# A change to a kernel

A Trainium2 kernel in raw Bass. Each change is traced through the code before it is run; then its result is given, and at the end why.

## The inputs

From the reference program:

~~~python
kernel_name = 'mk_gnn_resnorm_d4_gnn_r16_839b92'
~~~

The reference program's inputs, by name, type and shape:

~~~text
x: float32 [6250, 256]
src: int32 [106250]
dst: int32 [106250]
edge_weight: float32 [106250]
L0_gnn_w_self: float32 [256, 256]
L0_gnn_w_neigh: float32 [256, 256]
L1_gnn_W1: float32 [3, 256, 256]
L1_gnn_b1: float32 [3, 256]
L1_gnn_W2: float32 [3, 256, 256]
L1_gnn_b2: float32 [3, 256]
L1_gnn_eps: float32 [3]
L1_gnn_gamma: float32 [3, 256]
L1_gnn_beta: float32 [3, 256]
L2_gnn_W_gc: float32 [256, 256]
L2_gnn_b_gc: float32 [256]
L2_gnn_W_res: float32 [256, 256]
L2_gnn_b_res: float32 [256]
L2_gnn_Wg: float32 [256, 64]
L2_gnn_bg: float32 [64]
L2_gnn_w1: float32 [64, 256, 512]
L2_gnn_b1: float32 [64, 512]
L2_gnn_w2: float32 [64, 512, 256]
L2_gnn_b2: float32 [64, 256]
L2_gnn_gamma: float32 [256]
L2_gnn_beta: float32 [256]
L3_gnn_weight: float32 [256, 256]
L3_gnn_learnable_diag: float32 [256]
L3_gnn_bias: float32 [256]
~~~

## The kernel

This version passes the check below. Parts that the changes do not touch are left out, as marked.

~~~python
import itertools
import concourse.bass as bass
from concourse import mybir
from contextlib import ExitStack
N = 6250
E = 106250
D = 256
P = 128
NT = -(-N // P)
LAST = N - (NT - 1) * P
NPAD = NT * P
QT = 4
# ... lines 13 to 16 left out
HALF = 6
ROUND = 2 * HALF
ER = -(-EC // (2 * ROUND)) * 2
NCH = (-(-((E + (P - 1) * NT) // P) // HALF) | 1) * HALF
NH = NCH // HALF
NR = (NH + 1) // 2
EW = NCH
REC_ROWS = NCH * P + P * EW
PASSES = 6
# ... lines 26 to 37 left out
def general(nc, ctx, a, out, PS):
# ... lines 39 to 48 left out
    def dram(name, shape, dt=f32):
        return nc.dram_tensor(f"general_{name}", shape, dt, kind="Internal").ap()
# ... lines 51 to 64 left out
    B1C = sb("B1C", 2)
# ... lines 66 to 92 left out
    def bank(b, w=512, off=0):
        return PS[:, b * 512 + off:b * 512 + off + w]
# ... lines 95 to 139 left out
    s_m1 = sem("hidden_ready")
# ... lines 141 to 212 left out
    class Steps:
        def __init__(self, e, s):
            self.e, self.s, self.at, self.n, self.alone = e, s, 0, 0, False
        def link(self, ins):
            ins.then_inc(self.s, 1)
            self.at = self.at + 1
            self.n += 1
            wait(self.e, self.s, self.at) if self.alone else self.e.wait_ge(self.s, self.at)
            self.alone = False
        def count(self, ins):
            ins.then_inc(self.s, 1)
            self.at = self.at + 1
            self.n += 1
# ... lines 226 to 235 left out
        last = NT - (NQ - 1) * QT
# ... lines 237 to 266 left out
    def wmat(m, k):
        return WA[:, (m * 2 + k) * D:(m * 2 + k + 1) * D]
# ... lines 269 to 302 left out
        mm = nc.tensor.matmul
# ... lines 304 to 362 left out
        fn = nc.scalar.activation
# ... lines 364 to 382 left out
        for q, nt, _ in groups(act):
# ... lines 384 to 389 left out
        for q, nt, _ in groups(act):
# ... lines 391 to 472 left out
        for q, nt, _ in groups(dve):
# ... lines 474 to 482 left out
        for q, nt, _ in groups(dve, V, 6):
# ... lines 484 to 694 left out
        mm = nc.tensor.matmul
# ... lines 696 to 817 left out
    def general_act(act):
        S = Steps(act, s_act)
        fn = nc.scalar.activation
# ... lines 821 to 854 left out
        def normalise(key, q, nt, dst, second=0):
# ... lines 856 to 863 left out
        def early(k, q, nt, nxt):
# ... lines 865 to 931 left out
    def general_dve(dve):
        V = Steps(dve, s_dve)
# ... lines 934 to 1041 left out
        def add_half(k, i, h, more=True):
# ... lines 1043 to 1046 left out
            for j, t in enumerate(at_tile):
# ... lines 1048 to 1051 left out
                slot = h * HALF + j
# ... lines 1053 to 1067 left out
        def statistics(key, q, nt, second=0):
# ... lines 1069 to 1167 left out
WT = 18
# ... lines 1169 to 1173 left out
GC = 3
GT = WT // GC
SLOTS = 9
MORE = 3
RING = (SLOTS + MORE) // GC
RS = D + 4
CW = 3 * WT
STORED = 24
DENSE = [t for t in range(NT - 2) if t * STORED // (NT - 2) != (t + 1) * STORED // (NT - 2)]
# ... lines 1183 to 1203 stand in the diff
QB = [NT * n // QN for n in range(QN + 1)]
HEAD = QB[QA]
# ... lines 1206 to 1210 left out
XB = sorted({b for a, e in zip(QB, QB[1:]) for b in (a, (a + e + 1) // 2)} | {NT})
XN = len(XB) - 1
XA = 3
XW = max(b - a for a, b in zip(XB, XB[1:])) * P
RP = 2 * D
HST = RP + 2
PL = NT * HST
HNB = 3
# ... lines 1219 to 1221 left out
BIN = 64
BC = 26
STOREB = 21
# ... lines 1225 to 1257 stand in the diff
    assert len({e for e, *_ in ends}) == NT
    return sorted(ends)
SEQ = [_sequence(k) for k in range(PASSES)]
PLACE = [{tile: p for p, (_, tile, _, _) in enumerate(seq)} for seq in SEQ]
EVENTS = [{} for _ in range(PASSES)]
for _k in range(PASSES):
    for _p, (_e, _t, _, _) in enumerate(SEQ[_k]):
# ... lines 1265 to 1275 left out
REBUILD = [{} for _ in range(PASSES + 1)]
for _k in range(1, 5):
# ... lines 1278 to 1284 stand in the diff
LN_BN = 5 * NT
# ... lines 1286 to 1292 left out
assert max(COUNT_AT) < GROUPS[2]
# ... lines 1294 to 1302 stand in the diff
    f32r, u8 = mybir.dt.float32r, mybir.dt.uint8
# ... lines 1304 to 1306 left out
    with ctx:
# ... lines 1308 to 1320 left out
        def dram(name, shape, dt=f32):
            return nc.dram_tensor(name, shape, dt, kind="Internal").ap()
        frows = dram("edge_rows", (3, FLEN), i32)
        b5_dram = dram("bins_by_source", (P, 2 * NT * BC))
        tables = {0: a["x"], 5: dram("table5", (NPAD, D))}
# ... lines 1326 to 1332 stand in the diff
        ACC, Hb, X = (HH[:, n * NT * D:(n + 1) * NT * D] for n in range(3))
# ... lines 1334 to 1339 left out
        BB = -(-(WIDE_AT + XA * XW) // 8) * 8
# ... lines 1341 to 1350 left out
        TZT = sb("TZT", 2 * D)
        TM1 = sb("TM1", D)
# ... lines 1353 to 1355 left out
        B1C = sb("B1C", 2)
# ... lines 1357 to 1407 left out
        s_un = sem("bins_unpacked")
# ... lines 1409 to 1414 left out
        s_bd = sem("block_counts_moves_and_one_hots_built")
        s_bp = sem("block_ranks_begun_and_lanes_moved")
        s_oxs = sem("source_lane_one_hots_built")
        s_oxd = sem("target_lane_one_hots_built")
        s_bb = sem("block_banks_done")
        s_be = sem("block_banks_copied")
# ... lines 1421 to 1427 left out
        s_as = [sem(f"dense_tile{j}_stored") for j in range(2)]
        s_al = [sem(f"dense_part{j}_loaded") for j in range(QA)]
        s_ax = sem("dense_parts_widened")
        s_dq = sem("dense_parts_done")
# ... lines 1432 to 1444 left out
        s_m1 = sem("hidden_ready")
# ... lines 1446 to 1494 left out
        def bank(b, w=512, off=0):
            return PS[:, b * 512 + off:b * 512 + off + w]
# ... lines 1497 to 1516 left out
        HB = BB + 2 * NT * BC + 8 * WT + 3 * WT + 5 * WT // 2 + 2 * NT * (WT + 1) + 2 * NT + WT * BC * 5 // 2 + 8 * BC
# ... lines 1518 to 1520 left out
        spot, limit = [0], [PL]
        def scratch(cols, dt=f32):
            v = HH[:, spot[0]:spot[0] + cols]
            spot[0] += cols
            assert spot[0] <= limit[0]
            return v.bitcast(dt) if dt != f32 else v
        iota1 = scratch(2 * P)
        iota1b = scratch(P, bf16)
        UP = scratch(2)
        WXS = [scratch(2 * P) for _ in range(OWN)]
        WXD = [scratch(4 * P) for _ in range(OWN)]
        AW32 = [scratch(4 * P) for _ in range(OWN)]
        RAW5 = [scratch(2 * BC) for _ in range(2)]
        BINS5 = [scratch(4 * BC).rearrange("p (f c) -> p f c", f=4) for _ in range(2)]
        UNI = [scratch(BC, i32) for _ in range(3)]
        assert spot[0] <= NT * D
        OXS = [scratch(P, bf16) for _ in range(OXN)]
        OXD = [scratch(2 * P, bf16) for _ in range(OXN)]
        AST = [scratch(BC * P // 2, u8) for _ in range(2)]
# ... lines 1540 to 1545 stand in the diff
        BS = [scratch(WT), scratch(WT), bank(7, WT, 256)] + [scratch(WT) for _ in range(6)]
        BSI = [scratch(WT, i32) for _ in range(3)]
# ... lines 1548 to 1564 left out
        BINS = [scratch(4 * BC).rearrange("p (f c) -> p f c", f=4) for _ in range(2)]
# ... lines 1566 to 1591 left out
        spot[0], limit[0] = BB, AB_AT - 5 * D
# ... lines 1593 to 1617 left out
        spot[0] = 0
# ... lines 1619 to 1640 left out
            def link(self, ins):
                ins.then_inc(self.s, 1)
                self.at = self.at + 1
                self.n += 1
                wait(self.e, self.s, self.at) if self.alone else self.e.wait_ge(self.s, self.at)
                self.alone = False
# ... lines 1647 to 1678 left out
        def wmat(m, k):
            return WA[:, (m * 2 + k) * D:(m * 2 + k + 1) * D]
# ... lines 1681 to 1685 left out
        def slot_count(k, n, slot):
            return 16 * (n // RING + 1) + (16 * len(range(slot, 2 * NT, 8)) if k == 5 and slot < 8 else 0)
        def combine_count(n):
            return 16 * (len(range(n % 8 // GC, GBASE[5], RING)) + n // 8 + 1)
# ... lines 1690 to 1696 stand in the diff
        def operands_before(k, t):
# ... lines 1698 to 1706 left out
        def wait_planes(e, m, at=range(HNB)):
            for j in at:
                late = sum(by_pool(n) for n in range(j, m, HNB))
                early = len(range(j, m, HNB)) - late
                if early:
                    e.wait_ge(s_pl[j], 16 * early)
# ... lines 1713 to 1716 left out
        def hid(k, q):
            return (k - 1) * NT + q
# ... lines 1719 to 1727 left out
            return OHS[s][:, t * NE:(t + w) * NE]
# ... lines 1729 to 1735 stand in the diff
                more_made = min(made + PAIRS, known)
                if step == g:
                    return range(made, more_made)
                made = more_made
            return range(made, 2 * NT) if g >= STEPS[4] else range(0)
# ... lines 1741 to 1747 stand in the diff
                return bank(sums_bank(v), w), s_wq, NB * (v + 1)
            return bank((sparse_before(k) + i) % 2, w), s_prod, group(k, i * GT + GT - 1) + 1
        def tile_at(k, p):
# ... lines 1751 to 1758 stand in the diff
            return [(u, g - BUILD_AT[u]) for u, (of, _) in enumerate(BUILT) if of == k and 0 <= g - BUILD_AT[u] <= LASTB[k]]
        def weighted(u):
            return SUMMED.index(BUILT[u]) if BUILT[u] in SUMMED else None
        def pair_at(u, pos):
            own = BUILT[u][1] // 4
            return ([m for m in range(NB - 1) if m != own] + [NB - 1, own])[pos]
# ... lines 1765 to 1771 stand in the diff
            return 4 + (2 * ((NB * u + pos) % 2) if BUILT[u][0] == 5 else 0)
        def sums_bank(v):
# ... lines 1774 to 1779 stand in the diff
            return [b for b in range(4 * m, 4 * m + 4) if b < NT]
# ... lines 1781 to 1787 stand in the diff
        def rows_needed(k, r):
# ... lines 1789 to 1805 left out
        def _(sp):
# ... lines 1807 to 1818 left out
            def weights(k):
# ... lines 1820 to 1822 left out
                def vector(slot, src):
                    sp.dma_start(row(slot), src.partition_broadcast(P)).then_inc(s_w, 16)
# ... lines 1825 to 1859 left out
                    sp.dma_start(X0[0:LAST, (NT - 1) * D:NT * D], a["x"][(NT - 1) * P:N, :]).then_inc(s_x, 16)
# ... lines 1861 to 1866 stand in the diff
                m = new_row(k, p)
# ... lines 1868 to 1895 left out
            def widened_of(q):
# ... lines 1897 to 1906 stand in the diff
                if r == 0 and k == 1:
                    for j in range(2):
                        sp.wait_ge(s_as[j], 16 * len(range(j, ND, 2)))
# ... lines 1910 to 1916 stand in the diff
                        sp.wait_ge(s_u, nth(0, max(PLACE[0][q] for q in over)) + 1)
# ... lines 1918 to 1922 left out
            for k in range(5):
                if k in (1, 2, 3):
                    wait_planes(sp, k * NT)
# ... lines 1926 to 1938 stand in the diff
                        for q in range(QA):
                            load_quarter(k + 1, q)
                    for of, q in REFILL.get((k, g), []):
                        load_quarter(of, q)
                    if k == 0:
# ... lines 1944 to 1949 stand in the diff
                        if name == "X":
# ... lines 1951 to 2000 left out
            sp.wait_ge(s_cmp, len(SPARSE[5]))
# ... lines 2002 to 2014 left out
# ... lines 2015 to 2021 stand in the diff
# ... lines 2022 to 2035 left out
        def _(pool):
# ... lines 2037 to 2052 left out
            def gather(k, g):
# ... lines 2054 to 2059 left out
                for j in range(GC):
                    c = g % GT * GC + j
                    at_rows = IDX5[:, t * WT + c:t * WT + c + 1] if k == 5 else R[:, t, 1, c:c + 1].bitcast(u32)
                    slot = n % RING * GC + j
                    dense = k in DENSE_PASSES
                    to = slot_row(k, slot, 0, RP).bitcast(f32) if dense else slot_row(k, slot, 0, D)
                    pool.indirect_dma_start(to, None, planes[k] if dense else tables[k],
                                            bass.IndirectOffsetOnAxis(ap=at_rows, axis=0)).then_inc(s_slot[slot], 16)
# ... lines 2068 to 2094 left out
            pool.wait_ge(s_cmp, len(SPARSE[5]))
# ... lines 2096 to 2106 left out
        def _(pe):
# ... lines 2108 to 2121 left out
            def products(k, g):
# ... lines 2123 to 2127 left out
                for i in range(GC):
                    slot = n % RING * GC + i
                    c = g % GT * GC + i
                    pe.wait_ge(s_slot[slot], slot_count(k, n, slot))
# ... lines 2132 to 2138 left out
                    else:
                        last = mm(bank(j % 2, D), slot_pick(k, slot), slot_row(k, slot, 0, D), start=c == 0, stop=c == WT - 1)
                last.then_inc(s_prod, 1)
# ... lines 2142 to 2148 stand in the diff
                        pe.wait_ge(s_z, operands_before(*HELD[n - 2]))
                    if t == XB[x]:
                        pe.wait_ge(s_ax, e + 1)
                    if i == 0 and t % 3 == 0:
                        r = rebuilt(k, t // 3)
                        if r == 0:
                            pe.wait_ge(s_clean, 2)
                        if r == FIRST_ROWS // 3:
                            pe.wait_ge(s_clean, 3)
                        pe.wait_ge(s_rl[r % 3], 16 * (r // 3 + 1))
                    at_block = e % XA * XW + (t - XB[x]) * P
                    if k > 1:
                        last = mm(bank(5 + n % 2, RP), WIDE[:, at_block:at_block + P], plane(0, t, RP), start=t == 0, stop=t == NT - 1)
                    for m in range(2 if k == 1 else 0):
                        w = D + 2 if k == 1 and m == 1 else D
                        last = mm(bank(5 + n % 2, w), WIDE[:, at_block:at_block + P], plane(m, t, w), start=t == 0 and m == 0,
                                  stop=t == NT - 1 and m == 1, skip_group_check=True)
                    if t == XB[x + 1] - 1:
                        last.then_inc(s_dq, 1)
            def block_ranks(b, n):
                if n == 2:
                    pe.wait_ge(s_bd, 3 * b + 1)
                    mm(bank(7, NT), tri[:, :], BCNT, start=True, stop=True).then_inc(s_bp, 1)
                if n == 9:
                    pe.wait_ge(s_bd, 3 * b + 2)
# ... lines 2174 to 2177 left out
            def blocks_of(u, pos, b, sources, targets, slot):
                m, t = pair_at(u, pos), BUILT[u][1]
                spare = (slot - 1) % len(sources)
                for j in range(1 if m == NB - 1 else 2):
                    w = P if m == NB - 1 else 2 * P
                    own = 2 * m + j == t // 2
                    last = mm(bank(b, w, j * 2 * P), sources[slot][:, j * P:(j + 1) * P], targets[slot][:, j * 2 * P:j * 2 * P + w],
                              start=True, stop=not own, skip_group_check=True)
                    for c, half in ((0, 1), (1, 0), (1, 1)) if own else ():
                        o = (2 * c + half) * P
                        last = mm(bank(b, P, j * 2 * P + t % 2 * P), sources[spare][:, c * P:(c + 1) * P], targets[spare][:, o:o + P],
                                  start=False, stop=c == half == 1, skip_group_check=True)
                return last
            def count_blocks(u, pos):
                f = NB * u + pos
# ... lines 2193 to 2200 stand in the diff
                    pe.wait_ge(s_wp, f + 1)
# ... lines 2202 to 2208 stand in the diff
            def weighted_products(u, pos):
                v = weighted(u)
                f = NB * v + pos
# ... lines 2212 to 2218 left out
                sources = bins_of(pair_at(u, pos))
                for s in sources:
                    last = mm(bank(sums_bank(v), D), AW32[f % OWN][:, s % 4 * P:(s % 4 + 1) * P], x_tile(SUMMED[v][0], s),
# ... lines 2222 to 2230 stand in the diff
                    for pos in weighted_places(u, n - 3):
# ... lines 2232 to 2238 left out
            def transposes(k, p):
# ... lines 2240 to 2243 left out
                if n:
# ... lines 2245 to 2250 stand in the diff
                if k == 4:
                    pe.wait_ge(s_hs[p % 2], 16 * (p // 2 + 1))
                    held.append(HS[:, p % 2 * D:(p % 2 + 1) * D])
# ... lines 2254 to 2257 left out
            def hidden(k, q):
# ... lines 2259 to 2267 stand in the diff
                n = nth(k, q)
                if k in (1, 2, 3):
                    pe.wait_ge(s_m1, hid(k, q) + 1)
# ... lines 2271 to 2303 left out
                last.then_inc(s_lg, 1)
# ... lines 2305 to 2311 stand in the diff
                        products(k, g)
# ... lines 2313 to 2393 left out
            for g, j, c in chunks(pe):
# ... lines 2395 to 2401 left out
                before = slots[j]
# ... lines 2403 to 2407 left out
            for t in range(NT):
                pe.wait_ge(s_csq, t + 1)
                lanes = onesl[:, :] if t == NT - 1 else ones[:, :]
# ... lines 2411 to 2434 left out
        def _(act):
# ... lines 2436 to 2451 left out
            def operand(p):
# ... lines 2453 to 2457 left out
                fn(TZ[:, :], sums, ACT.Copy).then_inc(s_z, 1)
            def copy_transposes(k, q):
                n = nth(k, q)
                act.wait_ge(s_t, n + 1)
                if k in (1, 2, 3) and q:
                    act.wait_ge(s_mm1, hid(k, q))
# ... lines 2464 to 2466 left out
                fn(TZT[:, 0:w], bank(2, w), ACT.Copy).then_inc(s_zt, 1)
            def hidden(k, q):
                act.wait_ge(s_mm1, hid(k, q) + 1)
# ... lines 2470 to 2476 stand in the diff
                m = new_row(k, p)
# ... lines 2478 to 2489 left out
            def gate_copy(p):
                act.wait_ge(s_gate, p + 1)
                if p:
# ... lines 2493 to 2503 stand in the diff
                for pos in weighted_places(u, n - 2) if weighted(u) is not None else ():
                    f = NB * weighted(u) + pos
                    w = len(bins_of(pair_at(u, pos))) * P
                    act.wait_ge(s_bw, f + 1)
                    if f >= OWN:
                        act.wait_ge(s_wq, f - OWN + 1)
                    fn(AW32[f % OWN][:, 0:w], bank(weighted_bank(u, pos), w), ACT.Copy).then_inc(s_bwe, 1)
            def keep_bins(b):
                act.wait_ge(s_bd, 3 * b + 3)
                t = BINNED[b][1]
                new = BINS[b % 2][:, 2:4, :]
                for half in range(2):
                    lanes = slice(half * BIN, (half + 1) * BIN)
# ... lines 2517 to 2519 left out
                    if odd:
                        fn(B5[lanes, :, t, BC - 2:BC - 1], new[lanes, :, BC - 2:BC - 1], ACT.Copy)
                fn(B5[:, :, t, BC - 1:BC], new[:, :, BC - 1:BC], ACT.Copy).then_inc(s_bin, 1)
# ... lines 2523 to 2540 stand in the diff
                fn(to, to, ACT.Relu, bias=ones[:, 0:1], scale=-1.0).then_inc(s_oxs, 1)
            def weighted_one_hots(u, pos):
                fw = NB * weighted(u) + pos
                f = NB * u + pos
                act.wait_ge(s_oxs, f + 1)
                act.wait_ge(s_oxd, f + 1)
                if fw >= OWN:
                    act.wait_ge(s_bw, fw - OWN + 2)
# ... lines 2549 to 2559 left out
                    source_one_hots(u, pos)
# ... lines 2561 to 2568 stand in the diff
                    act.wait_ge(s_dq, e - XA + 1)
                lo, w = (XB[x] - QB[q]) * P, (XB[x + 1] - XB[x]) * P
                fn(WIDE[:, e % XA * XW:e % XA * XW + w], AB[n % QA][:, lo:lo + w], ACT.Copy).then_inc(s_ax, 1)
            def one_pass(k):
                for g in range(STEPS[k]):
# ... lines 2574 to 2577 left out
                    if g == 1:
# ... lines 2579 to 2588 stand in the diff
                        if name == "T":
# ... lines 2590 to 2610 left out
            fn(B1T, bank(2, 4 * NE), ACT.Copy).then_inc(s_b1c, 1)
            act.wait_ge(s_b1c, 1)
            def expert_copy_in(j, c):
# ... lines 2614 to 2616 left out
                fn(XTB[j], bank(0, D), ACT.Copy).then_inc(s_xt, 1)
# ... lines 2618 to 2620 left out
            def first_weights(c):
                wait(act, s_here_w, needs[c])
                fn(W1S[c % 2], HH[:, DS(slots[c] + W_AT, 2 * HID)], ACT.Copy).then_inc(s_w1, 1)
# ... lines 2624 to 2676 left out
        def _(dve):
# ... lines 2678 to 2700 left out
            def picks(k, g):
# ... lines 2702 to 2708 left out
                for j in range(GC):
                    c = t * WT + g % GT * GC + j
                    slot = n % RING * GC + j
# ... lines 2712 to 2719 left out
            def sort_into_bins(b, n):
                of, t = BINNED[b]
# ... lines 2722 to 2725 left out
                if n == 0:
# ... lines 2727 to 2751 left out
                    v.tensor_reduce(BCNT, ohs, AX.X, ALU.add).then_inc(s_bd, 1)
# ... lines 2753 to 2776 left out
                if n == 7:
# ... lines 2778 to 2780 left out
                    v.tensor_tensor(MVF, OHC.unsqueeze(2).broadcast_to((P, WT, 5, BC)),
                                    FLDP.rearrange("p f k -> p k f").unsqueeze(3).broadcast_to((P, WT, 5, BC)), ALU.mult).then_inc(s_bd, 1)
                if n == 10:
                    dve.wait_ge(s_bp, 2 * b + 2)
# ... lines 2785 to 2791 stand in the diff
                    moved = lambda f: bank(7, BC, 64 + f * BC)
# ... lines 2793 to 2800 stand in the diff
            def block_build(u, n):
# ... lines 2802 to 2808 stand in the diff
                    raw, bins = RAW5[i % 2], BINS5[i % 2]
# ... lines 2810 to 2816 left out
                    v.tensor_copy(bins[:, 3, :], raw[:, BC:2 * BC]).then_inc(s_un, 1)
                    dve.wait_ge(s_un, i + 1)
# ... lines 2819 to 2840 stand in the diff
                t = SPARSE[5][i]
# ... lines 2842 to 2877 left out
                if n == 5:
                    dve.wait_ge(s_cpp, i + 1)
                    moved = lambda f: bank(7, WT, 64 + f * WT)
# ... lines 2881 to 2886 left out
                    v.scalar_tensor_tensor(IDX5[:, c], PREST[:, 0:WT], float(P), moved(0), ALU.mult, ALU.add).then_inc(s_cmp, 1)
# ... lines 2888 to 2893 left out
            def one_hot(g):
# ... lines 2895 to 2900 left out
                v.tensor_tensor(OHH, LANES1[:, 0:NT].unsqueeze(1).broadcast_to((P, HCH, NT)),
                                SHIP.unsqueeze(2).broadcast_to((P, HCH, NT)), ALU.is_equal).then_inc(s_oh, 1)
            def background(k, g):
                for b, n in bin_step(k, g):
                    sort_into_bins(b, n)
                for u, n in build_step(k, g):
# ... lines 2907 to 2914 stand in the diff
                        V.link(v.tensor_scalar(OHI, SRCI, 7, None, ALU.arith_shift_right))
# ... lines 2916 to 2920 left out
                if k == 3:
# ... lines 2922 to 2925 left out
                    if g == 1:
                        dve.wait_ge(s_degq, 1)
# ... lines 2928 to 2935 stand in the diff
                        v.tensor_copy(onesb[:, :], ones[:, :])
# ... lines 2937 to 3079 left out
            def one_pass(k):
# ... lines 3081 to 3087 left out
                for g in range(STEPS[k]):
                    ahead = g + 2
# ... lines 3090 to 3117 left out
                    if k == 0 and g == GROUPS[0] - 10:
                        for j in range(2):
                            dve.wait_ge(s_as[j], 16 * len(range(j, ND, 2)))
                        dve.wait_ge(s_wq, NB * len(WEIGHTED[0]))
                        assert all(SEQ[0][PLACE[0][q]][0] + OFFSETS[0]["F"] < g for q in range(NT) if X0_AT + q * D < FIRST_ROWS * HST)
                        v.memset(PLANES3[:, 0:FIRST_ROWS, RP:HST].bitcast(f32), 1.0).then_inc(s_clean, 1)
            def block_constants():
# ... lines 3125 to 3127 left out
                V.link(v.memset(UP, 0.0))
                v.memset(UP[BIN:P, 0:1], float(P))
# ... lines 3130 to 3135 stand in the diff
                one_pass(k)
# ... lines 3137 to 3183 left out
            for n in range(2 * NT):
                if n >= OHN:
                    dve.wait_ge(s_inv, n - OHN + 1)
                v.tensor_scalar(OHC5[:, n % OHN * P:(n % OHN + 1) * P], iotab, CHUNK[:, n:n + 1], None, ALU.is_equal).then_inc(s_ohc, 1)
# ... lines 3188 to 3304 left out
~~~

## The check

Each version is built for the chip and then run in the instruction-level simulator with its race detector on. The run must end, and the outputs must be finite and agree with the reference within bounds. A version can fail by a data race, a semaphore race, a deadlock, NaN or inf, wrong values, a read of memory that it has not written, or a refusal by the build. The simulator fills memory that was never written with NaN and refuses most reads of bytes that still belong to an earlier tile.

## Change 1, to the kernel above

~~~diff
--- before.py
+++ after.py
@@ -1183,21 +1183,37 @@
 ND = len(DENSE)
 DENSE_PASSES = (1, 2, 3, 4)
 WEIGHTED = {0: DENSE[1:16:2], 5: sorted(DENSE[1::2] + DENSE[6:7])}
-SPARSE = [[t for t in range(NT) if t not in (DENSE if k in DENSE_PASSES else WEIGHTED[k])] for k in range(PASSES)]
+EARLY_SPARSE = [t for t in range(NT) if t not in DENSE]
+LATE = EARLY_SPARSE[2::3][:7]
+LATE4 = LATE[1::2] + LATE[:1]
+HELD_IN = {1: DENSE, 2: sorted(DENSE + LATE), 3: sorted(DENSE + LATE), 4: sorted(DENSE + LATE4)}
+STORED_AT = {t: i for i, t in enumerate(DENSE + LATE)}
+NS = len(STORED_AT)
+DBASE = [sum(len(HELD_IN[j]) for j in DENSE_PASSES if j < k) for k in range(PASSES)]
+SPARSE = [[t for t in range(NT) if t not in (HELD_IN[k] if k in DENSE_PASSES else WEIGHTED[k])] for k in range(PASSES)]
 GROUPS = [GT * len(SPARSE[k]) for k in range(PASSES)]
 GBASE = [sum(GROUPS[:k]) for k in range(PASSES + 1)]
-DSTEPS = GT * (len(SPARSE[1]) - 2)
+DSTEPS = {k: GT * (len(SPARSE[k]) - 2) for k in DENSE_PASSES}
 APART = 9
-SORTED1 = 13
+SORTED1 = 15
+APART1 = 2 * APART
+PACE1 = 16
+APART3 = 10
 SHORT = {0: 0, 1: 2, 2: 4, 3: 5, 4: 6, 5: 7, 6: 9, 8: 10, 9: 11}
-BINNED = [(0, t) for t in DENSE] + [(1 if j < SORTED1 else 3, t) for j, t in enumerate(SPARSE[1])]
-BIN_AT = [APART * i for i in range(ND)] + [3 + 11 * (i % SORTED1) for i in range(NT - ND)]
-BUILT = [(0, t) for t in DENSE] + [(5, t) for t in WEIGHTED[5]]
+UNHELD = [t for t in EARLY_SPARSE if t not in LATE]
+SORT_LATER = [t for pair in zip(LATE, UNHELD) for t in pair] + UNHELD[len(LATE):]
+assert sorted(SORT_LATER) == EARLY_SPARSE
+BINNED = [(0, t) for t in DENSE] + [(1 if j < SORTED1 else 3, t) for j, t in enumerate(SORT_LATER)]
+BIN_AT = [APART * i for i in range(ND)] + [3 + (APART * i if i < SORTED1 else APART3 * (i - SORTED1)) for i in range(NT - ND)]
+BUILT = [(0, t) for t in DENSE] + [(1, t) for t in LATE] + [(5, t) for t in WEIGHTED[5]]
+BIN_OF = [BINNED.index(b) if b in BINNED else None for b in BUILT]
 PACE = GT * (NT - len(WEIGHTED[5])) // len(WEIGHTED[5]) - 1
-BUILD_AT = [APART * i for i in range(ND)] + [PACE * i for i in range(len(WEIGHTED[5]))]
+BUILD_AT = [BIN_AT[b] for b in BIN_OF[:NS]] + [PACE * i for i in range(len(WEIGHTED[5]))]
 SUMMED = [(k, t) for k in (0, 5) for t in WEIGHTED[k]]
 NB = 13
 OXN = 12
+OXN1 = 4
+ASN1 = 2
 OWN = 3
 QN = 7
 QA = 4
@@ -1225,33 +1241,33 @@
 MCR = 120
 WBUF = 8
 PACK_AT = [1 + 25 * i // 8 for i in range(len(SPARSE[5]))]
-LASTB = {0: 26, 5: 7 + PACE}
+LASTB = {0: 26, 1: 14 + PACE1, 5: 7 + PACE}
 OFFSETS = [dict(Z=1, T=2, L=3, A=4, F=5, Q=6, F2=7, N=8, R=9, S=10)] + \
     [dict(O=-1, Z=1, T=2, H=3, L=4, F=5, Q=6, F2=7, R=8, S=9)] * 2 + \
     [dict(O=-1, Z=1, T=2, H=3, L=4, X=4, F=5, Q=6, F2=7, Q2=8, F3=9, N=9, R=10, S=11)] + \
     [dict(O=-1, Z=1, T=2, L=4, F=5, GT=6, G=8, LG=9), dict(Z=1, T=2, L=3, F=4, Q=5, F2=6, N=7)]
 STEPS = [GROUPS[k] + max(9, *OFFSETS[k].values()) for k in range(PASSES)]
-def dense_step(b):
-    return (b - HEAD) * DSTEPS // (ND * NT - HEAD) if b >= HEAD else -1
+def dense_step(k, b):
+    return (b - HEAD) * DSTEPS[k] // (len(HELD_IN[k]) * NT - HEAD) if b >= HEAD else -1
 def widened_at(k, e):
     i, x = divmod(e, XN)
     b = i * NT + XB[x]
     if b < HEAD:
         return k - 1, GROUPS[k - 1] + HEAD_AT[b] - 1
-    return k, max(0, dense_step(b) - 1)
+    return k, max(0, dense_step(k, b) - 1)
 def freed_at(k, q):
     i, n = divmod(q, QN)
     return widened_at(k, i * XN + max(x for x in range(XN) if XB[x] < QB[n + 1]))
 def _sequence(k):
     ends = [(GT * j + GT - 1, q, "sparse", j) for j, q in enumerate(SPARSE[k])]
-    for i, q in enumerate(DENSE if k in DENSE_PASSES else WEIGHTED[k]):
+    for i, q in enumerate(HELD_IN[k] if k in DENSE_PASSES else WEIGHTED[k]):
         if k in DENSE_PASSES:
-            last = dense_step((i + 1) * NT - 1)
+            last = dense_step(k, (i + 1) * NT - 1)
         else:
             last = BUILD_AT[BUILT.index((k, q))] + LASTB[k]
         if k in DENSE_PASSES:
-            taken = {e for e, *_ in ends}
-            last = next(e for e in itertools.count(last) if e % GT in (1, 3) and e not in taken)
+            taken = {e for e, *_ in ends} | {GT * len(SPARSE[k]) + GT - 1}
+            last = next(e for e in itertools.count(last) if not taken & {e - 1, e, e + 1})
         else:
             last += (2 - last) % GT
         ends.append((last, q, "dense" if k in DENSE_PASSES else "weighted", i))
@@ -1278,7 +1294,7 @@
     _at = 0
     for _r in range(RBG):
         _stored = max(SEQ[_k - 1][PLACE[_k - 1][t]][0] for t in range(3 * _r, min(3 * _r + 3, NT))) + OFFSETS[_k - 1]["S"]
-        _at = max(_at + 1, _stored + 2, (GROUPS[0] - 6 if _k == 1 else DSTEPS + 1) + _r)
+        _at = max(_at + 1, _stored + 2, (GROUPS[0] - 6 if _k == 1 else DSTEPS[_k - 1] + 1) + _r)
         REBUILD[_k][_at] = _r
 FIN_BN = 4 * NT
 FIN_5 = FIN_BN + NQ
@@ -1294,9 +1310,9 @@
 WIDEN = {}
 REFILL = {}
 for _k in DENSE_PASSES:
-    for _e in range(ND * XN):
+    for _e in range(len(HELD_IN[_k]) * XN):
         WIDEN.setdefault(widened_at(_k, _e), []).append((_k, _e))
-    for _q in range(QA, ND * QN):
+    for _q in range(QA, len(HELD_IN[_k]) * QN):
         REFILL.setdefault(freed_at(_k, _q - QA), []).append((_k, _q))
 def gnn(nc, a, out):
     f32, i32, u32, bf16 = mybir.dt.float32, mybir.dt.int32, mybir.dt.uint32, mybir.dt.bfloat16
@@ -1326,7 +1342,7 @@
         planes = [dram(f"planes{k}", (NPAD, RP)) if k in DENSE_PASSES else None for k in range(PASSES)]
         feats_dram = dram("features", (NPAD, D))
         ys_dram = dram("expert_outputs", (MCR * P, D))
-        a_dram = dram("dense_blocks", (ND, P, NT * P), u8)
+        a_dram = dram("dense_blocks", (NS, P, NT * P), u8)
         x2_dram = dram("second_outputs", (NPAD, D))
         base = -(-nc.sbuf_base // 32) * 32
         HH = sb("HH", 3 * NT * D)
@@ -1540,6 +1556,12 @@
         X0 = HH[:, spot[0]:spot[0] + NT * D]
         X0_AT = spot[0]
         assert X0_AT + NT * D <= PL
+        spot[0], limit[0] = HB, HB + 3 * EW
+        iota1b1 = scratch(P, bf16)
+        UP1 = scratch(2)
+        OXS1 = [scratch(P, bf16) for _ in range(OXN1)]
+        OXD1 = [scratch(2 * P, bf16) for _ in range(OXN1)]
+        AST1 = [scratch(P, u8) for _ in range(ASN1)]
         spot[0], limit[0] = BB, HB
         B5ALL = scratch(2 * NT * BC)
         B5 = B5ALL.rearrange("p (f s c) -> p f s c", f=2, s=NT)
@@ -1690,7 +1712,7 @@
         def sparse_before(k):
             return sum(len(SPARSE[j]) for j in range(k))
         GATHERED = [(k, t) for k in range(PASSES) for t in SPARSE[k]]
-        HELD = [(k, t) for k in DENSE_PASSES for t in DENSE]
+        HELD = [(k, t) for k in DENSE_PASSES for t in HELD_IN[k]]
         def gathered(k, g):
             j = sparse_before(k) + g // GT
             return j, GATHERED[j][1]
@@ -1729,7 +1751,7 @@
         def earlier(t):
             return PREV[:, t * NE:(t + 1) * NE]
         def lanes_at(g):
-            free = range(DSTEPS, STEPS[4])
+            free = range(DSTEPS[4], STEPS[4])
             made = 0
             for step in free:
                 known = 2 * max([RANKED[p + 1] for p in range(NT) if SEQ[4][p][0] + OFFSETS[4]["LG"] < step] + [0])
@@ -1741,7 +1763,7 @@
         def total(k, p, w=D):
             _, q, kind, i = SEQ[k][p]
             if kind == "dense":
-                n = (k - 1) * ND + i
+                n = DBASE[k] + i
                 return bank(5 + n % 2, w), s_dq, XN * (n + 1)
             if kind == "weighted":
                 v = SUMMED.index((k, q))
@@ -1751,8 +1773,8 @@
             return SEQ[k][p][1]
         def events(k, g):
             return sorted(EVENTS[k].get(g, []), key=lambda e: (e[1], OFFSETS[k][e[0]]))
-        def blocks(g):
-            return [b for b in range(HEAD, ND * NT) if dense_step(b) == g]
+        def blocks(k, g):
+            return [b for b in range(HEAD, len(HELD_IN[k]) * NT) if dense_step(k, b) == g]
         def head_blocks(x):
             return [b for b in range(HEAD) if HEAD_AT[b] == x]
         def build_step(k, g):
@@ -1765,7 +1787,14 @@
         def places(n, steps=NB):
             return [pos for pos in range(NB) if pos * steps // NB == n]
         def one_hot_places(u, n):
-            return places(n - 9, APART) if BUILT[u][0] == 0 else places(n - 4, PACE)
+            return counted(u, n - 9) if BUILT[u][0] < 5 else places(n - 4, PACE)
+        def counted(u, n):
+            return places(n, {0: APART, 1: PACE1}[BUILT[u][0]]) if BUILT[u][0] < 5 else []
+        def parts_stored(j, before):
+            return 16 * (len(range(j, ND, 2)) + len(range(j, before, ASN1)))
+        def ring_at(u, pos):
+            f = NB * u + pos
+            return (f % OXN, OXN) if BUILT[u][0] == 0 else ((f - NB * ND) % OXN1, OXN1)
         def weighted_places(u, n):
             return places(n - 11) if BUILT[u][0] == 0 else places(n - 5, PACE)
         def weighted_bank(u, pos):
@@ -1774,6 +1803,8 @@
             return 3 + (2 * (v % 2) if SUMMED[v][0] == 5 else 0)
         def x_tile(k, t):
             return tile(X0 if k == 0 else X, t)
+        def hidden_bank(k, b):
+            return bank(2, P, D + b * P) if k == 1 else bank(3, P, b * P)
         def layer_bank(k):
             return 4 if k in DENSE_PASSES else 2
         def bins_of(m):
@@ -1781,7 +1812,7 @@
         def weighted_pairs(f):
             return sum(weighted(n // NB) is not None for n in range(max(f, 0)))
         def bin_step(k, g):
-            return [(b, SHORT.get(g - BIN_AT[b], -1) if k == 0 else g - BIN_AT[b])
+            return [(b, SHORT.get(g - BIN_AT[b], -1) if k < 2 else g - BIN_AT[b])
                     for b, (of, _) in enumerate(BINNED) if of == k and 0 <= g - BIN_AT[b] <= 11]
         def compaction(c):
             return [(i, c - PACK_AT[i]) for i in range(len(SPARSE[5])) if 0 <= c - PACK_AT[i] <= 5]
@@ -1861,6 +1892,12 @@
             def store_block(i):
                 sp.wait_ge(s_be, NB * (i + 1))
                 sp.dma_start(a_dram[i], AST[i % 2][:, 0:NT * P]).then_inc(s_as[i % 2], 16)
+            def store_part(u, pos):
+                f = NB * (u - ND) + pos
+                m = pair_at(u, pos)
+                w = len(bins_of(m)) * P
+                sp.wait_ge(s_be, NB * u + pos + 1)
+                sp.dma_start(a_dram[u][:, m * 512:m * 512 + w], AST1[f % ASN1][:, 0:w]).then_inc(s_as[f % ASN1], 16)
             def store_row(k, p):
                 q = tile_at(k, p)
                 rows = slice(q * P, (q + 1) * P)
@@ -1897,10 +1934,14 @@
                 return sum(b < QB[q + 1] for b in XB[:-1])
             def load_quarter(k, a):
                 i, q = divmod(a, QN)
-                n = (k - 1) * ND * QN + a
+                n = DBASE[k] * QN + a
                 if n >= QA:
                     sp.wait_ge(s_ax, XN * ((n - QA) // QN) + widened_of((n - QA) % QN))
                 w = (QB[q + 1] - QB[q]) * P
+                i = STORED_AT[HELD_IN[k][i]]
+                if k == 2 and q == 0 and i >= ND:
+                    for j in range(ASN1):
+                        sp.wait_ge(s_as[j], parts_stored(j, NB * len(LATE)))
                 sp.dma_start(AB[n % QA][:, 0:w], a_dram[i][:, QB[q] * P:QB[q + 1] * P]).then_inc(s_al[n % QA], 16)
             def load_rows(k, r):
                 n = rebuilt(k, r)
@@ -1910,7 +1951,7 @@
                     sp.wait_ge(s_wq, NB * len(WEIGHTED[0]))
                 wait_planes(sp, rows_needed(k, r))
                 if r == 0 and k > 1:
-                    sp.wait_ge(s_dq, XN * ND * (k - 1))
+                    sp.wait_ge(s_dq, XN * DBASE[k])
                 if k == 1:
                     over = [q for q in range(NT) if X0_AT + q * D < (3 * r + 3) * HST and X0_AT + (q + 1) * D > 3 * r * HST]
                     if over:
@@ -1926,13 +1967,13 @@
                 if k == 4:
                     for j in range(2):
                         sp.wait_ge(s_fe[j], 16 * len(range(j, NT, 2)))
-                if k == 1:
+                if k == 2:
                     sp.wait_ge(s_clean, 4)
                     sp.dma_start(SRCI[0:EP, 0:EC], a["src"].rearrange("(p c) -> p c", c=EC)).then_inc(s_in, 16)
                 if k == 3:
                     sp.wait_ge(s_hist, NHG)
                 for g in range(STEPS[k]):
-                    if k < 4 and g == (GROUPS[0] - 8 if k == 0 else DSTEPS):
+                    if k < 4 and g == (GROUPS[0] - 8 if k == 0 else DSTEPS[k]):
                         if k == 0:
                             for j in range(2):
                                 sp.wait_ge(s_as[j], 16 * len(range(j, ND, 2)))
@@ -1944,6 +1985,10 @@
                         for i, n in build_step(0, g):
                             if n == STOREB:
                                 store_block(i)
+                    if k == 1:
+                        for u, n in build_step(1, g):
+                            for pos in counted(u, n - 13):
+                                store_part(u, pos)
                     for name, p in events(k, g):
                         if name == "O" and k == 4:
                             load_own(k, p)
@@ -2015,7 +2060,7 @@
             for g in range(STEPS[5]):
                 for u, n in build_step(5, g):
                     if n == 0:
-                        v = u - ND
+                        v = u - NS
                         if v >= 2:
                             sp.wait_ge(s_un, v - 1)
                         load_bins(RAW5[v % 2], BUILT[u][1], v % 2)
@@ -2142,7 +2187,7 @@
             def dense(k, found):
                 for b in found:
                     i, t = divmod(b, NT)
-                    n = (k - 1) * ND + i
+                    n = DBASE[k] + i
                     x = next(x for x in range(XN) if XB[x] <= t < XB[x + 1])
                     e = XN * n + x
                     if t == 0 and n >= 2:
@@ -2193,8 +2238,11 @@
                 pe.wait_ge(s_oxs, f + 1)
                 pe.wait_ge(s_oxd, f + 1)
                 if f >= 2:
-                    pe.wait_ge(s_be, f - 1)
-                blocks_of(u, pos, 5 + f % 2, OXS, OXD, f % OXN).then_inc(s_bb, 1)
+                    pe.wait_ge(s_be, f - 1 if BUILT[u][0] == 0 else f)
+                if BUILT[u][0] == 0:
+                    blocks_of(u, pos, 5 + f % 2, OXS, OXD, f % OXN).then_inc(s_bb, 1)
+                else:
+                    blocks_of(u, pos, 3, OXS1, OXD1, ring_at(u, pos)[0]).then_inc(s_bb, 1)
             def weighted_blocks(u, pos):
                 f = NB * weighted(u) + pos
                 if BUILT[u][0] == 0:
@@ -2202,7 +2250,7 @@
                 else:
                     pe.wait_ge(s_oxs, NB * u + pos + 1)
                     pe.wait_ge(s_oxd, NB * u + pos + 1)
-                ahead = 2 if BUILT[u][0] == 5 and pos + NB * (u - ND) >= 2 else 1
+                ahead = 2 if BUILT[u][0] == 5 and pos + NB * (u - NS) >= 2 else 1
                 if f >= ahead:
                     pe.wait_ge(s_bwe, f + 1 - ahead)
                 blocks_of(u, pos, weighted_bank(u, pos), WXS, WXD, f % OWN).then_inc(s_bw, 1)
@@ -2222,9 +2270,8 @@
                               start=pos == 0 and s == sources[0], stop=pos == NB - 1 and s == sources[-1], skip_group_check=True)
                 last.then_inc(s_wq, 1)
             def block_build(u, n):
-                if BUILT[u][0] == 0:
-                    for pos in places(n - 11, APART):
-                        count_blocks(u, pos)
+                for pos in counted(u, n - 11):
+                    count_blocks(u, pos)
                 if weighted(u) is not None:
                     for pos in weighted_places(u, n - 1):
                         weighted_blocks(u, pos)
@@ -2245,6 +2292,8 @@
                     pe.wait_ge(s_zt, n)
                 if k in (0, 5) and n or k == 1 and p == 0:
                     pe.wait_ge(s_u, n)
+                if k == 1 and p or k == 2 and p == 0:
+                    pe.wait_ge(s_m1, hid(k, p))
                 held = [TZ[:, :]]
                 if k == 0:
                     held.append(tile(X0, tile_at(k, p)))
@@ -2259,9 +2308,11 @@
                 pe.wait_ge(s_zt, nth(k, q) + 1)
                 if hid(k, q):
                     pe.wait_ge(s_m1, hid(k, q))
+                if k == 2 and q == 0:
+                    pe.wait_ge(s_be, NB * NS)
                 for b in range(2):
                     for d in range(2):
-                        last = mm(bank(3, P, b * P), wmat(0, d)[:, b * P:(b + 1) * P], TZT[:, d * P:(d + 1) * P],
+                        last = mm(hidden_bank(k, b), wmat(0, d)[:, b * P:(b + 1) * P], TZT[:, d * P:(d + 1) * P],
                                   start=d == 0, stop=d == 1)
                 last.then_inc(s_mm1, 1)
             def layer(k, q):
@@ -2305,7 +2356,7 @@
             def one_pass(k):
                 for g in range(STEPS[k]):
                     if k in DENSE_PASSES:
-                        dense(k, blocks(g))
+                        dense(k, blocks(k, g))
                     if k < 4 and g >= GROUPS[k]:
                         dense(k + 1, head_blocks(g - GROUPS[k]))
                     if g < GROUPS[k]:
@@ -2470,7 +2521,7 @@
                 if hid(k, q):
                     act.wait_ge(s_mm, nth(k, q))
                 for b in range(2):
-                    last = fn(TM1[:, b * P:(b + 1) * P], bank(3, P, b * P), ACT.Relu, bias=B1C[:, b:b + 1])
+                    last = fn(TM1[:, b * P:(b + 1) * P], hidden_bank(k, b), ACT.Relu, bias=B1C[:, b:b + 1])
                 last.then_inc(s_m1, 1)
             def normalise(k, p):
                 q = tile_at(k, p)
@@ -2493,11 +2544,16 @@
                     act.wait_ge(s_lg, p)
                 fn(TM1[:, :], bank(3, D), ACT.Copy).then_inc(s_gatec, 1)
             def block_copies(u, n):
-                for pos in places(n - 12, APART) if BUILT[u][0] == 0 else ():
+                for pos in counted(u, n - 12):
                     f = NB * u + pos
                     m = pair_at(u, pos)
                     w = len(bins_of(m)) * P
                     act.wait_ge(s_bb, f + 1)
+                    if BUILT[u][0] == 1:
+                        j = (f - NB * ND) % ASN1
+                        act.wait_ge(s_as[j], parts_stored(j, f - NB * ND))
+                        fn(AST1[j][:, 0:w], bank(3, w), ACT.Copy).then_inc(s_be, 1)
+                        continue
                     if pos == 0 and u >= 2:
                         act.wait_ge(s_as[u % 2], 16 * (u // 2))
                     fn(AST[u % 2][:, m * 512:m * 512 + w], bank(5 + f % 2, w), ACT.Copy).then_inc(s_be, 1)
@@ -2523,18 +2579,19 @@
             def source_one_hots(u, pos):
                 f = NB * u + pos
                 m = pair_at(u, pos)
-                if BUILT[u][0] == 0:
+                if BUILT[u][0] < 5:
+                    slot, deep = ring_at(u, pos)
                     if pos == 0:
-                        act.wait_ge(s_bd, 3 * u + 3)
-                    if f >= OXN:
-                        act.wait_ge(s_bb, f - OXN + 2)
-                    to, lanes = OXS[f % OXN], BINS[u % 2]
+                        act.wait_ge(s_bd, 3 * BIN_OF[u] + 3)
+                    if f >= deep:
+                        act.wait_ge(s_bb, f - deep + 2)
+                    to, lanes = (OXS if BUILT[u][0] == 0 else OXS1)[slot], BINS[BIN_OF[u] % 2]
                 else:
                     if pos == 0:
-                        act.wait_ge(s_un, u - ND + 1)
+                        act.wait_ge(s_un, u - NS + 1)
                     fw = NB * weighted(u) + pos
                     act.wait_ge(s_bw, fw - OWN + 2)
-                    to, lanes = WXS[fw % OWN], BINS5[(u - ND) % 2]
+                    to, lanes = WXS[fw % OWN], BINS5[(u - NS) % 2]
                 for j in range(2):
                     last = fn(to[:, j * P:(j + 1) * P], iota[:, :], ACT.Square, bias=lanes[:, 1, 2 * m + j:2 * m + j + 1], scale=-1.0)
                 S.link(last)
@@ -2561,8 +2618,8 @@
             def widen(k, e):
                 i, x = divmod(e, XN)
                 q = next(q for q in range(QN) if QB[q] <= XB[x] < QB[q + 1])
-                n = (k - 1) * ND * QN + i * QN + q
-                e += (k - 1) * ND * XN
+                n = DBASE[k] * QN + i * QN + q
+                e += DBASE[k] * XN
                 if XB[x] == QB[q]:
                     act.wait_ge(s_al[n % QA], 16 * (n // QA + 1))
                 if e >= XA:
@@ -2579,10 +2636,10 @@
                         act.wait_ge(s_w, w_count(k))
                     if k == 3 and g == 3:
                         act.wait_ge(s_deg, 2)
+                    for u, n in build_step(k, g):
+                        block_copies(u, n)
                     for of, e in WIDEN.get((k, g), []):
                         widen(of, e)
-                    for u, n in build_step(k, g):
-                        block_copies(u, n)
                     for name, p in events(k, g):
                         if name == "Z" and k == 0:
                             operand(p)
@@ -2785,7 +2842,7 @@
                     bins = BINS[b % 2]
                     if b >= 2:
                         dve.wait_ge(s_bin, b - 1)
-                        dve.wait_ge(s_oxs, NB * min(b - 1, ND))
+                        dve.wait_ge(s_oxs, NB * sum(early in BIN_OF for early in range(b - 1)))
                         before = [u for u in range(min(b - 1, ND)) if weighted(u) is not None]
                         if before:
                             dve.wait_ge(s_wp, NB * len(before))
@@ -2793,8 +2850,9 @@
                     V.link(v.tensor_copy(bins[:, 3, :], moved(2)))
                     V.link(v.tensor_tensor(bins[:, 3, :], bins[:, 3, :], moved(3), ALU.add))
                     V.link(v.tensor_tensor(bins[:, 3, :], bins[:, 3, :], moved(4), ALU.add))
-                    if of == 0:
-                        v.tensor_scalar(bins[:, 0, :], moved(0), UP[:, t % 2:t % 2 + 1], None, ALU.add)
+                    if b in BIN_OF:
+                        up = UP if of == 0 else UP1
+                        v.tensor_scalar(bins[:, 0, :], moved(0), up[:, t % 2:t % 2 + 1], None, ALU.add)
                         v.tensor_scalar(bins[:, 1, :], moved(1), -1.0, None, ALU.add)
                     V.link(v.tensor_scalar(bins[:, 2, :], moved(0), float(t * P - 1), 256.0, ALU.add, ALU.mult))
                     v.tensor_tensor(bins[:, 2, :], bins[:, 2, :], moved(1), ALU.add).then_inc(s_bd, 1)
@@ -2802,7 +2860,7 @@
                 of, t = BUILT[u]
                 v_ = weighted(u)
                 if of == 5 and n == 2:
-                    i = u - ND
+                    i = u - NS
                     dve.wait_ge(s_raw[i % 2], raw_count(i % 2, i))
                     if i >= 2:
                         dve.wait_ge(s_oxs, NB * (u - 1))
@@ -2819,22 +2877,24 @@
                 for pos in one_hot_places(u, n):
                     f = NB * u + pos
                     m = pair_at(u, pos)
-                    if of == 0:
+                    if of < 5:
+                        slot, deep = ring_at(u, pos)
                         if pos == 0:
-                            dve.wait_ge(s_bd, 3 * u + 3)
-                        if f >= OXN:
-                            dve.wait_ge(s_bb, f - OXN + 2)
-                        if weighted_pairs(f - OXN + 1):
+                            dve.wait_ge(s_bd, 3 * BIN_OF[u] + 3)
+                        if f >= deep:
+                            dve.wait_ge(s_bb, f - deep + 2)
+                        if of == 0 and weighted_pairs(f - OXN + 1):
                             dve.wait_ge(s_wp, weighted_pairs(f - OXN + 1))
+                        targets, ramp = (OXD, iota1b) if of == 0 else (OXD1, iota1b1)
                     else:
                         fw = NB * v_ + pos
                         dve.wait_ge(s_bw, fw - OWN + 2)
                     for j in range(2):
                         c = slice(2 * m + j, 2 * m + j + 1)
-                        if of == 0:
-                            last = v.tensor_scalar(OXD[f % OXN][:, j * 2 * P:(j + 1) * 2 * P], iota1b, BINS[u % 2][:, 0, c], None, ALU.is_equal)
+                        if of < 5:
+                            last = v.tensor_scalar(targets[slot][:, j * 2 * P:(j + 1) * 2 * P], ramp, BINS[BIN_OF[u] % 2][:, 0, c], None, ALU.is_equal)
                         else:
-                            last = v.tensor_scalar(WXD[fw % OWN][:, j * 2 * P:(j + 1) * 2 * P], iota1, BINS5[(u - ND) % 2][:, 0, c], BINS5[(u - ND) % 2][:, 3, c],
+                            last = v.tensor_scalar(WXD[fw % OWN][:, j * 2 * P:(j + 1) * 2 * P], iota1, BINS5[(u - NS) % 2][:, 0, c], BINS5[(u - NS) % 2][:, 3, c],
                                                    ALU.is_equal, ALU.mult)
                     last.then_inc(s_oxd, 1)
             def compact(i, n):
@@ -2907,8 +2967,11 @@
                     block_build(u, n)
                 if k == 5 and g == 0:
                     block_constants()
-                if k == 1:
+                if k == 2:
                     if g == 0:
+                        dve.wait_ge(s_bb, NB * NS)
+                        for j in range(ASN1):
+                            dve.wait_ge(s_as[j], parts_stored(j, NB * len(LATE)))
                         v.memset(SRCI, -1).then_inc(s_clean, 1)
                     if g == 3:
                         dve.wait_ge(s_in, 16)
@@ -2928,8 +2991,8 @@
                         V.link(v.reciprocal(RIN[:, :], RIN[:, :]))
                         v.reciprocal(ROUT[:, :], ROUT[:, :]).then_inc(s_deg, 1)
                 if k == 4:
-                    if g == DSTEPS:
-                        dve.wait_ge(s_dq, XN * ND * 4)
+                    if g == DSTEPS[4]:
+                        dve.wait_ge(s_dq, XN * (DBASE[4] + len(HELD_IN[4])))
                     lane_one_hots(lanes_at(g))
                     if g == 2:
                         v.tensor_copy(trib[:, :], tri[:, :])
@@ -3130,6 +3193,8 @@
                 V.link(v.memset(UP[0:BIN, 1:2], float(P)))
             v.memset(BADV[:, :], 0.0)
             block_constants()
+            v.tensor_copy(iota1b1, iota1)
+            V.link(v.tensor_copy(UP1, UP))
             for g in range(2):
                 picks(0, g)
             for k in range(5):
~~~

### Trace

1. Hunks in order.
   - Constants: `LATE`, `HELD_IN`, `STORED_AT`, `DBASE`, per-pass `DSTEPS`, new `BINNED`/`BIN_AT`/`BUILT`/`BUILD_AT`.
   - `LASTB[1]`, `dense_step(k, b)`, and a new spacing rule in `_sequence`; `REBUILD`, `WIDEN` and `REFILL` follow.
   - `a_dram` grows to `NS` entries. New scratch `iota1b1`, `UP1`, `OXS1`, `OXD1`, `AST1` lies at `HB`.
   - `HELD`, `total`, `blocks`, `counted`, `parts_stored`, `ring_at`, `hidden_bank`, `bin_step`.
   - SP: `store_part`, a wait on `s_as` in `load_quarter`, the `SRCI` load moved to pass 2.
   - PE: `dense`, `count_blocks` on bank 3, waits on `s_m1` and `s_be`.
   - ACT: copies into `AST1`, `BIN_OF` indices, `block_copies` ahead of `widen`.
   - DVE: `BIN_OF` indices, `SRCI` memset moved to pass 2, setup copies.

2. Numbers. `NT` = 49, `GT` = 18/3 = 6. `DENSE` is 1, 3, ..., 45, 46, so `ND` = 24. `EARLY_SPARSE` has 25 tiles; `LATE` is 4, 10, 16, 22, 28, 34, 40; `LATE4` is 10, 22, 34, 4. `HELD_IN` sizes are 24, 31, 31, 28 and `DBASE` is 0, 0, 24, 55, 86, 114. `SPARSE` sizes for passes 1 to 4 are 25, 18, 18, 21. `DSTEPS` is 138, 96, 96, 114. `HEAD` = 49*4//7 = 28.

3. Does the late build fit pass 1? `SORT_LATER` puts `LATE` at even j, 0 to 12, all under `SORTED1` = 15. Builds start at 3, 21, ..., 111. `counted` with `PACE1` = 16 puts pos 0 at 0, pos 6 at 7 and pos 12 at 14. Stores end at n = 27, and the last build ends at 111 + 30 = 141, below 150. One-hots occupy n = 9 to 23 and the next tile starts its own at 27, so f stays monotone.

4. Is `BINS[0]` overwritten early? Late bins are b = 24, 26, ..., all in `BINS[0]`. For b = 26 the wait is `NB * sum(early in BIN_OF for early in range(b - 1))` = 13*25, covering u = 24 on ACT. DVE's own reads precede it in program order, with `V.link` waits between them and the write of `bins[:, 0, :]`. This closes.

5. `AST1` ring of two. The f-th late part uses j = f % 2; ACT waits for `parts_stored(j, f)`: for f = 2, j = 0 it is 16*(12 + 1), meaning the 12 dense stores counted on `s_as[0]` plus part 0. The final value for j = 0 is 16*(12 + 46). `load_quarter(2, ...)` waits for it before the first late tile, at i = 2, q = 0, and later quarters follow on the SP queue. DRAM visibility rests on full counts, as needed.

6. Bank 2 now holds transposes at 0:256 and the pass-1 hidden layer at 256:512. Can PE write while ACT reads the same bank? The Trainium skill's PSUM page says any two engines on one bank and quadrant collide even at disjoint columns. Transposes wait for `s_m1` at `hid(k, p)`, that is, every earlier relu; hidden products wait for `s_zt`. For p = 0 of pass 2 the wait is 49. H(p) sorts before T(p+1) even when ends differ by one step, so these waits resolve. For bank 3, `s_be` at `NB * NS` = 403 guards pass 2's first hidden.

7. Moved `SRCI`: the DVE memset in pass 2 waits for `s_bb` = 403 and both `s_as` totals; SP's pass-2 load waits for `s_clean` 4. The producers of `s_bb` and `s_as` are issued by the end of pass 1, and the memset stands at step 0 of DVE's pass 2, so no cycle appears here. `COUNT_AT`, bounded by `GROUPS[2]` = 108, is left out.

8. The dense rate. Earlier every pass spread 24 tiles over 138 steps: 49*138/1148 = 5.89 steps a tile. Pass 2 now spreads 31 over 96: 49*96/1491 = 3.15. PE still uses two accumulators, `bank(5 + n % 2, ...)`, and at `t == 0 and n >= 2` issues `pe.wait_ge(s_z, operands_before(*HELD[n - 2]))`. Does the operand of tile n-2 always become ready without later PE work?

9. Pass 2 sequence. i = 0: b = 48 gives 20*96//1491 = 1, so e = 1. i = 1: b = 97 gives 69*96//1491 = 4. Sparse ends are 5, 11, .... e = 4 touches 5; 5 is taken; 6 touches 5; 7 is free. So the order starts with place 0 at 1, place 1 (sparse) at 5, place 2 (dense i = 1) at 7.

10. Start of i = 3: b = 147, 119*96//1491 = 7. So `blocks(2, 7)` covers b = 137 to 152, including t = 0 of n = 24 + 3 = 27. `HELD[25]` is dense i = 1 of pass 2, place 2, in the same bank 6. PE therefore waits in step 7 for the operand of place 2, whose Z event is at 7 + 1 = 8.

11. Can that Z complete while PE stands there? Place 1 has T at 5 + 2 = 7. In PE's `one_pass`, `dense(k, blocks(k, g))` comes first in the step, before products and events, so `transposes(2, 1)` is behind the blocked wait. Those transposes read `TZ[:, :]`, the single operand buffer. Place 2's operand must overwrite `TZ` only after place 1 was transposed; the engine forming it must wait for that `s_t`. ACT's `copy_transposes` for place 1 at step 7 also waits for `s_t`. Hence Z(2) waits for T(1), T(1) sits behind PE's wait, and that wait needs Z(2).

12. Is the old schedule free of this? Old i = 0 ended at nominal 2, placed at 3, and tile 2 began at 8. In general, a delay of at most 3 against a spacing near 5.89 leaves Z at least a step earlier than the waiting block. Pass 1 keeps 138 steps and 24 tiles, so it has the same margin. The body of `operands_before` is left out, but a lower value would let bank 6 be overwritten before its sums were read.

13. Other places: `a_dram[u]` agrees with `STORED_AT`, since `BUILT` lists `DENSE + LATE` first. `iota1b1` and `UP1` are written in setup before pass 0. Pass 3's bins end at 3 + 90 + 11 = 104, inside its steps. No earlier fault shows in these.

14. Weighing: late builds, bank sharing and moved loads close. In pass 2, step 7, PE waits for an operand that depends on transposes later in its own queue, on every schedule. The forecast is a deadlock; the unseen `operands_before` is the remaining doubt.

Verdict before the run: it deadlocks (chance of passing: 25 in 100).

### Result

The version deadlocked.

~~~text
DeadlockException: Deadlock detected!
simulate(): machine quiescent with 8 timeline(s) still parked — deadlock:
  Core 0: PE waits for DVE, DVE waits for ACT, ACT waits for PE.
  The program has branches, so an instruction said to be still to come may never run.
  Core 0: PE is stuck at I-29359 (EventSemaphore, just before kernel.py:2206): operands_ready (Sem188) is 100 and must be >= 101. DVE I-83486 (TensorTensor, kernel.py:3040) would add 1, but comes 6 instructions after I-83474, where DVE is stuck; 193 more instructions would add to it.
  Core 0: DVE is stuck at I-83474 (Reciprocal, kernel.py:3086): deviations_ready (Sem197) is 98 and must be >= 99. ACT I-60122 (Activation, kernel.py:2502) would add 1, but comes 4 instructions after I-60115, where ACT is stuck; 208 more instructions would add to it.
  Core 0: ACT is stuck at I-60115 (Activation, kernel.py:2628): dense_parts_done (Sem167) is 378 and must be >= 379. PE I-29363 (Matmult, kernel.py:2206) would add 1, but comes 4 instructions after I-29359, where PE is stuck; 1217 more instructions would add to it.
  Core 0: PL is stuck at I-9368 (RegisterMove, just before kernel.py:2111): product_groups_done (Sem187) is 403 and must be >= 404. PE I-29373 (Matmult, kernel.py:2178) would add 1, but comes 10 instructions after I-29359, where PE is stuck; 550 more instructions would add to it.
  Core 0: SP is stuck at I-1420 (DMACopy, kernel.py:1945): dense_parts_widened (Sem166) is 381 and 
~~~

## Trying a fix

Step 10 found it: `operands_ready` 100 against 101 is place 2 of pass 2 (98 + 3), awaited at tile 27 after `dense_parts_done` 14*27 = 378. `dense_step` must follow actual placements in every dense pass, keeping `SEQ` and two accumulators; the SP line is cut.

~~~diff
--- before.py
+++ after.py
@@ -1248,6 +1248,9 @@
     [dict(O=-1, Z=1, T=2, L=4, F=5, GT=6, G=8, LG=9), dict(Z=1, T=2, L=3, F=4, Q=5, F2=6, N=7)]
 STEPS = [GROUPS[k] + max(9, *OFFSETS[k].values()) for k in range(PASSES)]
+PLACED = {}
 def dense_step(k, b):
-    return (b - HEAD) * DSTEPS[k] // (len(HELD_IN[k]) * NT - HEAD) if b >= HEAD else -1
+    if b < HEAD:
+        return -1
+    return max((b - HEAD) * DSTEPS[k] // (len(HELD_IN[k]) * NT - HEAD), PLACED.get((k, b // NT - 2), -3) + 3)
 def widened_at(k, e):
     i, x = divmod(e, XN)
@@ -1269,4 +1272,5 @@
             taken = {e for e, *_ in ends} | {GT * len(SPARSE[k]) + GT - 1}
             last = next(e for e in itertools.count(last) if not taken & {e - 1, e, e + 1})
+            PLACED[k, i] = last
         else:
             last += (2 - last) % GT
~~~

A tile now starts at least two steps after the Z event of the tile two before it, and widening and refills follow. Placements stay the same: in pass 2 tile 28 stands at 91, so tile 30 starts at 94 and ends at 95, still below `DSTEPS[2]` = 96. The risk is a second fault in pass 2 or later, which the deadlock hid: denser steps, moved loads, or left-out waits. The schedule itself looks free of cycles. Chance of passing: 66 in 100.

The patched version passed the check.

The run confirms that the cycle is gone and that nothing behind it fails the check; the patched version was not run on a chip. The patch cures the order and loosens no wait. The last tile of pass 2 now starts at step 94 instead of 92. The sentence "A tile now starts at least two steps after the Z event of the tile two before it" holds by the new bound only from the third tile of each pass on: for the first two, `PLACED.get` finds no entry, and they keep their old steps. "`dense_step` must follow actual placements" is too strong: placements closer to the due steps are another possible repair. The edge for passes 1, 3 and 4 was not tested alone.

## Why change 1 failed

Steps 9 and 10 give the wait that holds PE. The way back runs through program order, not through `TZ`. In its step 8 DVE sorts F2 of place 0 (1 + 7) before Z of place 2 (7 + 1), and F2 needs the deviation that ACT makes in Q of place 0, step 7. In that step ACT runs `widen` before its events, and the widening for e = 381 waits for the first part of tile 27, which PE holds back. The bodies of F2 and Q are left out; the two events are named from `OFFSETS`, the printed order of events and the count of 99 in the message.

The deciding rule, from the code and the message, is each engine's program order against its waits. Before the change, 5.89 steps a tile against a delay of at most 3 kept each operand's Z ahead of the reuse of its bank. These are real semaphore waits, so a chip would hang; the Trainium skill's hang page names unsatisfiable waits as a cause.

The trace in hindsight. The forecast was right, but the trace closed the cycle by a link other than the one the message reports. Steps 8 to 10 decided it, and they hold.

Step 11, "Hence Z(2) waits for T(1)", is not the link that stopped the run: DVE stands earlier, at the Reciprocal for place 0, and ACT stands in `widen`. That step rested on a left-out wait on `s_t`; whether it would also block was not run. Step 14 repeats it: "depends on transposes later in its own queue"; in the cycle that the message reports, what PE holds back is the `s_dq` increment of tile 27's first part.

The result settles the doubt about `operands_before`: the bound at this wait is 101. The patched version leaves that wait as it is.

To carry over. When more tiles are packed into fewer steps over two accumulators, compute for each tile the step of its operand against the step where tile n + 2 takes the bank, and follow each engine's order within those steps, prefetch waits such as `widen` included.
